# A change to a kernel

A Trainium2 kernel in raw Bass. Each change is traced through the code before it is run; then its result is given, and at the end why.

## The inputs

From the reference program:

~~~python
kernel_name = 'mk_perceiver_d1_seqx_r8_c32f46'
~~~

The reference program's inputs, by name, type and shape:

~~~text
x: float32 [128, 32, 128]
ctx_1024: float32 [128, 257, 128]
mask_Bx1x1xS2_if1: int32 [128, 1, 1, 257]
L0_xattn_Wq: float32 [128, 128]
L0_xattn_bq: float32 [128]
L0_xattn_Wk: float32 [128, 128]
L0_xattn_bk: float32 [128]
L0_xattn_Wv: float32 [128, 128]
L0_xattn_bv: float32 [128]
L0_xattn_Wo: float32 [128, 128]
L0_xattn_bo: float32 [128]
L0_attn_W_qkv: float32 [128, 384]
L0_attn_b_qkv: float32 [384]
L0_attn_W_out: float32 [128, 128]
L0_attn_b_out: float32 [128]
L0_ffn_router_w: float32 [4, 128, 4]
L0_ffn_router_b: float32 [4, 4]
L0_ffn_ln_g: float32 [4, 4, 128]
L0_ffn_ln_b: float32 [4, 4, 128]
L0_ffn_w1: float32 [4, 4, 128, 512]
L0_ffn_b1: float32 [4, 4, 512]
L0_ffn_w2: float32 [4, 4, 512, 128]
L0_ffn_b2: float32 [4, 4, 128]
~~~

## The kernel

This version passes the check below. Parts that the changes do not touch are left out, as marked.

~~~python
import struct
from contextlib import ExitStack
import concourse.bass as bass
from concourse import mybir
F32 = mybir.dt.float32
F16 = mybir.dt.float16
I32 = mybir.dt.int32
ALU = mybir.AluOpType
ACT = mybir.ActivationFunctionType
AX = mybir.AxisListType
P = 128
D = 128
H = 16
DH = D // H
G = 4
GH = H // G
GD = GH * DH
SQ = 32
# ... lines 19 to 22 left out
def wait(eng, sem, value):
    if not isinstance(value, int) or value > 0:
        eng.wait_ge(sem, value)
# ... lines 26 to 42 left out
RSTD_STEPS = 12
def inverse_deviation(dve, seed, rstd, work, tmp, var, done, base):
    newton(dve, rstd, work, tmp, done, emit_rstd(dve, seed, rstd, work, var, done, base))
    dve.wait_ge(done, base + RSTD_STEPS)
def build(nc, x, ctx, mask, Wq, bq, Wk, bk, Wv, bv, Wo, bo, W_qkv, b_qkv, W_out, b_out,
          router_w, router_b, ln_g, ln_b, w1, b1, w2, b2, out):
    B, _, _ = x.shape
    SK = ctx.shape[1]
    KM = SK - 1
    KC = KM // P
    T = B * SQ
    NT = T // P
    PB = P // SQ
# ... lines 56 to 61 left out
    with ExitStack() as whole:
        def sb(scope, name, shape, dt):
            return scope.enter_context(nc.sbuf_tensor(name, shape, dt))
        def sem(name):
            return whole.enter_context(nc.semaphore(name))
        pair = [whole.enter_context(nc.psum_tensor(f"pair{i}", [P, 1024], F32)) for i in range(4)]
        bank = [pair[i // 2][:, 512 * (i % 2):512 * (i % 2) + 512] for i in range(8)]
        xs = sb(whole, "xs", [P, NT, D], F32)
        ident = sb(whole, "ident", [P, P], F32)
        ident16 = sb(whole, "ident16", [P, P], F16)
        seed = sb(whole, "seed", [P, 2, NT], I32)
# ... lines 73 to 79 left out
        CW = 16 * (4 + 2 * GH)
        boutR = sb(whole, "boutR", [P, D], F32)
        st2 = sb(whole, "st2", [P, NT, 6], F32)
        c_w, c_st = sem("c_w"), sem("c_st")
        PARTS = 3
        NROW = PARTS * GD
        NB4 = 4 * PB
        mv2 = sb(whole, "mv2", [P, NT, 2], F32)
        rs2, rw2, rt2, nb2 = (sb(whole, f"rs2_{i}", [P, NT], F32) for i in range(4))
        xm = sb(whole, "xm", [P, 4, D], F32)
        xmT = sb(whole, "xmT", [P, 4 * P], F32)
# ... lines 91 to 97 stand in the diff
        k2_d = nc.dram_tensor("k2_parts_dram", [2, G, GD, PARTS, 4 * P], F16, kind="Internal").ap()
        v2_d = nc.dram_tensor("v2_dram", [2, NB4, SQ, D], F32, kind="Internal").ap()
        c_ln, c_xm = sem("c_ln"), sem("c_xm")
        c_xT, c_xTc, c_pq, c_pv = sem("c_xT"), sem("c_xTc"), sem("c_pq"), sem("c_pv")
        c_hi, c_lo, c_vn = sem("c_hi"), sem("c_lo"), sem("c_vn")
# ... lines 103 to 107 left out
        def blocks_first(t):
            return t.rearrange("p (b q) -> p q b", q=SQ)
# ... lines 110 to 124 left out
        def place_queries_keys(sp, m2):
            rows = DH * PARTS
# ... lines 127 to 137 left out
        KROW, SROW = NROW + 1, NROW + 2
# ... lines 139 to 221 left out
        RB, TB = pair[0], pair[1]
        WB, OB, MB = bank[4:6], bank[6], bank[7]
        OW = 2 * H * DE
        LB = OB[:, OW:OW + G * PB]
# ... lines 226 to 911 left out
        L, E, _, F = w1.shape
        FC = F // P
        LE = L * E
        SHIFT = 2
        w1p = sb(whole, "w1p", [P, LE + SHIFT, 2, F], F16)
        w2p = sb(whole, "w2p", [P, LE + SHIFT, 2, FC, D], F16)
        w1f = w1p[:, :, :, :].rearrange("p x s f -> p (x s f)").bitcast(F32).rearrange("p (x f) -> p x f", f=F)
        w2f = w2p[:, :, :, :, :].rearrange("p x s c h -> p (x s c h)").bitcast(F32).rearrange("p (x f) -> p x f", f=F)
        rwf = sb(whole, "rwf", [P, L, E], F32)
        rows = sb(whole, "rows", [P, P], F32)
# ... lines 922 to 927 stand in the diff
            qkh = [qkh[0], [sb(S, f"qkh1{k}", [P, 4 * P], F16) for k in range(2)]]
            qkl = [qkl[0], [sb(S, f"qkl1{k}", [P, 4 * P], F16) for k in range(2)]]
            vn = [vn[0], sb(S, "vn1", [P, 4, D], F32)]
            Q2 = [Q2[0], sb(S, "Q2_1", [NROW, G, GH, SQ, NB4], F16)]
            K2 = [K2[0], sb(S, "K2_1", [NROW, G, 4 * P], F16)]
            V2 = [V2[0], sb(S, "V2_1", [P, NB4, G, GD], F32)]
            dif = [sb(S, f"dif{i}", [P, PB, G, SQ], F32) for i in range(2)]
            mx2 = [sb(S, f"mx2_{i}", [P, PB, G], F32) for i in range(2)]
            sm2 = [sb(S, f"sm2_{i}", [P, PB, G], F32) for i in range(4)]
            rc2 = [sb(S, f"rc2_{i}", [P, PB, G], F32) for i in range(4)]
            pr = [sb(S, f"pr{i}", [P, PB, G, SQ], F32) for i in range(4)]
            pT = [sb(S, f"pT{i}", [P, PB * P], F32) for i in range(2)]
# ... lines 940 to 945 stand in the diff
            c_tr, c_trc, c_o, c_oc, c_on, c_oT, c_y, c_yr = (sem("c_tr"), sem("c_trc"), sem("c_o"), sem("c_oc"),
                                                             sem("c_on"), sem("c_oT"), sem("c_y"), sem("c_yr"))
            WRN = 16 * 2 * PARTS
            class Step:
                def __init__(self, it, c):
                    self.it, self.c, self.s = it, c, 2 * it + c
                def block(self, k):
                    b = Tokens4(self.it, self.c + k)
                    return b if not isinstance(b.n, int) or 0 <= b.n < NBLK else None
                def fresh(self, k):
                    b = self.block(k)
                    return b if b and not (isinstance(b.n, int) and b.n == 0) else None
# ... lines 958 to 979 left out
            with nc.Block() as block:
                @block.sync
                def _(sp):
                    sp.wait_ge(c_pool, 1)
                    sp.dma_start(rows[0:LE, :], ln_g.rearrange("l e h -> (l e) h")).then_inc(e_row, 16)
                    sp.dma_start(rows[32:32 + LE, :], ln_b.rearrange("l e h -> (l e) h")).then_inc(e_row, 16)
                    sp.dma_start(rows[64:64 + LE * FC, :], b1.rearrange("l e (c f) -> (l e c) f", f=P)).then_inc(e_row, 16)
                    sp.dma_start(rwf[:, :, :], router_w.rearrange("l h e -> h l e")).then_inc(e_small, 16)
                    sp.dma_start(rbR[:, :, :].rearrange("p l e -> p (l e)"),
                                 router_b.rearrange("(a l) e -> a (l e)", a=1).broadcast_to((P, LE))).then_inc(e_small, 16)
                    for r in (0, 32):
                        sp.dma_start(b2f[r:r + LE, :], b2.rearrange("l e h -> (l e) h")).then_inc(e_small, 16)
                    w1_rows = w1.rearrange("l e h f -> h (l e) f")
                    w2_rows = w2.rearrange("l e (c f) h -> f (l e c) h", f=P)
                    def step(st):
                        f, new = st.block(2), st.fresh(2)
                        v = st.fresh(1)
                        if v:
                            wait(sp, c_o, 4 * (v.n - 1))
                            sp.wait_ge(c_pool, 3)
                            sp.wait_ge(c_vw[v.m2], 16 * (v.d2 + 1))
                            place_values(sp, v.m2)
                        if new:
                            for k in range(2):
                                write_queries_keys(sp, f.n, f.d2, f.m2, k)
                            write_values(sp, f.n, f.m2)
                            sp.wait_ge(c_pool, 3)
                            sp.wait_ge(c_wr[f.m2], WRN * (f.d2 + 1))
                            wait(sp, c_s, 4 * f.n - 4)
                            place_queries_keys(sp, f.m2)
                        if f:
                            n = LE // NBLK
                            own = bass.ds(n * f.n + SHIFT, n)
                            sp.dma_start(w1f[:, own, :], w1_rows[:, bass.ds(n * f.n, n), :]).then_inc(e_w, 16)
                            sp.dma_start(w2f[:, own, :].rearrange("p x (c h) -> p (x c) h", c=FC),
                                         w2_rows[:, bass.ds(FC * n * f.n, FC * n), :]).then_inc(e_w, 16)
                    blocks(step)(sp)
                    sp.wait_ge(e_row, 48)
                    sp.wait_ge(e_small, 64)
                    sp.wait_ge(e_w, 16 * 2 * NBLK)
# ... lines 1020 to 1025 stand in the diff
                    def step(st):
                        f = st.block(2)
                        for w in range(4):
                            sc, nm, tr, pv, ot, y = side_by_side(st, w)
                            if f and w == 0:
                                pool.wait_ge(c_wm, 3)
                                wait(pool, c_on, GH * (4 * st.s - 1))
                                pool.wait_ge(c_xm, 4 * f.n + 4)
                                blk = bass.ds(4 * f.n, 4)
                                pool.tensor_tensor(xs[:, blk, :], xs[:, blk, :], boutR[:, :].unsqueeze(1).broadcast_to((P, 4, D)),
                                                   ALU.add).then_inc(c_bias, 1)
                            if pv is not None:
                                i, r = (w + 1) % 2, (w - 1) % 4
                                pool.wait_ge(c_rc, pv + 1)
                                pool.wait_ge(c_oc, pv + 1)
                                pool.wait_ge(c_bias, f.n + 1 if f else NBLK)
                                wait(pool, c_oT, pv - 1)
                                for h in range(GH):
                                    own = slice(SQ * h, SQ * (h + 1))
                                    pool.tensor_tensor(on2[i][own, :, :, :], of[i][own, :, :, h, :],
# ... lines 1046 to 1051 stand in the diff
                    def step(st):
# ... lines 1053 to 1058 stand in the diff
                            if f and w in (1, 2):
                                k = w - 1
                                act.wait_ge(c_pq, 2 * f.n + w)
                                wait(act, c_wr[f.m2], WRN * f.d2)
# ... lines 1063 to 1066 left out
                                act.activation(out, src, ACT.Identity, bias=bqk_c[:, k:k + 1]).then_inc(c_hi, 1)
                            if f and w == 3:
                                act.wait_ge(c_pv, f.n + 1)
                                wait(act, c_vw[f.m2], 16 * f.d2)
                                act.activation(vn[f.m2][:, :, :], bank[0][:, :].rearrange("p (t c) -> p t c", t=4),
                                               ACT.Copy).then_inc(c_vn, 1)
                            if w == 3 and st.block(3):
# ... lines 1074 to 1077 left out
                                for k in range(4):
                                    t = bass.ds(4 * b.n + k, 1)
                                    act.activation(xm[:, k, :], xs[:, t, :].rearrange("p a c -> p (a c)"), ACT.Identity,
                                                   scale=rs2[:, t], bias=nb2[:, t]).then_inc(c_xm, 1)
# ... lines 1082 to 1091 left out
                            if sc is not None:
                                i = (w + 2) % 4
                                act.wait_ge(c_dif, sc + 1)
                                wait(act, c_tr, sc - 3)
                                act.activation(pr[i][:, :, :, :], dif[w % 2][:, :, :, :], ACT.Exp).then_inc(c_exp, 1)
                    blocks(step)(act)
                @block.vector
                def _(dve):
                    def prepare():
                        dve.wait_ge(c_st, NT)
                        dve.bn_aggr(mv2[:, NT - 1, :], st2[:, NT - 1, :]).then_inc(c_ln, 1)
                        dve.wait_ge(c_ln, NT + RSTD_STEPS + 1)
# ... lines 1104 to 1113 stand in the diff
                                dve.wait_ge(c_s, sc + 1)
                                dve.tensor_reduce(mx2[i][:, :, :], sv, AX.X, ALU.max).then_inc(c_mx, 1)
                                dve.wait_ge(c_mx, sc + 1)
                                wait(dve, c_exp, sc - 1)
                                dve.tensor_tensor(dif[i][:, :, :, :], sv, mx2[i][:, :, :].unsqueeze(3).broadcast_to((P, PB, G, SQ)),
                                                  ALU.subtract).then_inc(c_dif, 1)
# ... lines 1120 to 1133 left out
                            if ot is not None:
                                dve.wait_ge(c_on, GH * (ot + 1))
                                wait(dve, c_y, ot - 1)
                                dve.transpose(out=oT2[w % 2][:, :, :].rearrange("p b q -> p (b q)"),
                                              in_=on2[w % 2][:, :, :, :].rearrange("p b g d -> p (b g d)")).then_inc(c_oT, 1)
                            if y is not None:
                                dve.wait_ge(c_y, y + 1)
                                dve.wait_ge(c_bias, (st.block(0) if w == 3 else st.block(-1)).n + 1)
                                dve.tensor_tensor(xs[:, bass.ds(y, 1), :], bank[7][:, 0:D].unsqueeze(1),
                                                  xs[:, bass.ds(y, 1), :], ALU.add).then_inc(c_yr, 1)
                                dve.wait_ge(c_yr, y + 1)
# ... lines 1145 to 1156 stand in the diff
                                if w == 2:
                                    pe.wait_ge(c_qk[m], 16 * (GH + 1) * (bl.d2 + 1))
                                wait(pe, c_dif, sc - 1)
                                t = (w + 2) % 4
                                for b in range(PB):
                                    for g in range(G):
                                        last = pe.matmul(bank[2 + w % 2][:, (b * G + g) * SQ:(b * G + g + 1) * SQ],
                                                         Q2[m][:, g, :, :, t * PB + b].rearrange("k h q -> k (h q)"),
                                                         K2[m][:, g, (t * PB + b) * SQ:(t * PB + b + 1) * SQ], start=True, stop=True)
                                last.then_inc(c_s, 1)
                            if f and w == 0:
                                wait(pe, c_vn, f.n)
                                pe.wait_ge(c_xm, 4 * f.n + 4)
                                for k in range(4):
                                    last = pe.transpose(bank[0][:, k * P:(k + 1) * P], xm[:, k, :], ident[:, :])
# ... lines 1172 to 1176 left out
                            if f and w == 3:
                                for k in range(4):
                                    last = pe.matmul(bank[0][:, k * D:(k + 1) * D], xmT[:, k * P:(k + 1) * P], Wqkv[:, 2 * D:E3],
                                                     start=True, stop=True)
                                last.then_inc(c_pv, 1)
                            if tr is not None:
                                pe.wait_ge(c_exp, tr + 1)
                                wait(pe, c_trc, tr - 1)
                                for b in range(PB):
                                    last = pe.transpose(bank[4 + w % 2][:, b * P:(b + 1) * P],
# ... lines 1187 to 1193 left out
                            if pv is not None:
                                bl = st.block((w - 1) // 4)
# ... lines 1196 to 1199 left out
                                wait(pe, c_oc, pv)
                                t = (w - 1) % 4
                                for b in range(PB):
                                    last = pe.matmul(bank[6][:, b * P:(b + 1) * P],
                                                     pT[(w + 1) % 2][:, b * P:(b + 1) * P],
# ... lines 1205 to 1328 stand in the diff
            mv4 = [sb(S, f"mv4_{i}", [P, 4, 2], F32) for i in range(2)]
            rs4 = [sb(S, f"rs4_{i}", [P, 4], F32) for i in range(2)]
            rw4 = [sb(S, f"rw4_{i}", [P, 4], F32) for i in range(2)]
            rt4, sd4 = (sb(S, f"rt4_{i}", [P, 4], F32) for i in range(2))
# ... lines 1333 to 1335 left out
            lg, lc, sL, z, th, sel, sel2, rank = (sb(S, n, [P, 4, E], F32)
# ... lines 1337 to 1339 left out
            gt, ge = (sb(S, n, [P, 4, E, E], F32) for n in ("gt", "ge"))
# ... lines 1341 to 1348 left out
            LNS = 8 + RSTD_STEPS
# ... lines 1350 to 1353 left out
            RSTEPS = 14
# ... lines 1355 to 1408 left out
            with nc.Block() as block:
                @block.sync
                def _(sp):
                    for b in range(NBLK):
                        sp.wait_ge(d_acc, ACC0 + 4 * E * (LAST + b + 1))
                        sp.dma_start(out_tiles[:, 4 * b:4 * b + 4, :], hs[:, 4 * b:4 * b + 4, :]).then_inc(o_out, 16)
                    sp.wait_ge(o_out, 16 * NBLK)
                @block.gpsimd
                def _(pool):
                    def unit(u, v, f, third, e, final):
                        if u:
                            h = FC // 2
                            pool.wait_ge(d_hi, 2 * u.n + 1)
                            wait(pool, d_y, u.n - 1)
                            pool.tensor_tensor(gl[u.m2][:, 0:h, :], gf[u.m2][:, 0:h, :], gh[u.m2][:, 0:h, :],
                                               ALU.subtract).then_inc(d_loP, 1)
                    steps(pool, unit)
                @block.scalar
                def _(act):
                    def unit(u, v, f, third, e, final):
                        if u:
                            for c in range(FC):
                                act.wait_ge(d_h, FC * u.n + c + 1)
                                if c == 0:
                                    wait(act, d_loP, u.n - 1)
                                    wait(act, d_loD, u.n - 1)
                                act.activation(gf[u.m2][:, c, :], hb[c][:, :], ACT.Gelu, scale=1.0 / WS,
                                               bias=b1c[:, u.step.expert(u.e), c]).then_inc(d_g, 1)
                                if c % 2 == 1:
                                    wait(act, d_y, u.n - 1)
                                    act.wait_ge(d_g, FC * u.n + c + 1)
                                    act.activation(gh[u.m2][:, c - 1:c + 1, :], gf[u.m2][:, c - 1:c + 1, :],
                                                   ACT.Copy).then_inc(d_hi, 1)
                        if f and e == 1:
                            act.wait_ge(d_xT, f.n + 1)
                            wait(act, d_h, FC * E * (f.n - 1))
                            act.activation(xh[f.m2][:, :], tbk[:, :], ACT.Copy).then_inc(d_xh, 1)
# ... lines 1446 to 1451 stand in the diff
                    def deviations(f):
                        base = LNS * f.n
                        mv, rs, rw = mv4[f.m2], rs4[f.m2], rw4[f.m2]
                        dve.wait_ge(d_acc, 4 * E * f.n + 4 * E)
                        for k in range(4):
                            dve.bn_stats(st4[:, k, :], hs[:, f.tile(k), :].rearrange("p a c -> p (a c)")).then_inc(d_ln, 1)
                        dve.wait_ge(d_ln, base + 4)
                        dve.memset(turn[:, :], 0.0)
                        for k in range(4):
                            dve.bn_aggr(mv[:, k, :], st4[:, k, :]).then_inc(d_ln, 1)
                        dve.wait_ge(d_ln, base + 8)
                        inverse_deviation(dve, seed, rs[:, :], rw[:, :], rt4[:, :], mv[:, :, 1], d_ln, base + 8)
                    def normalise(f, final):
                        mv, rs = mv4[f.m2], rs4[f.m2]
                        dve.wait_ge(d_ln, LNS * f.n + LNS)
                        wait(dve, d_xT, f.n)
                        for k in range(4):
                            dve.tensor_scalar(xc[:, k, :], hs[:, f.tile(k), :].rearrange("p a c -> p (a c)"),
                                              mv[:, k, 0:1], rs[:, k:k + 1], ALU.subtract, ALU.mult).then_inc(d_x, 1)
                        if final:
# ... lines 1472 to 1477 stand in the diff
                        wait(dve, d_y, u.n - 1)
                        dve.scalar_tensor_tensor(gl[u.m2][:, h:FC, :], gf[u.m2][:, h:FC, :], 1.0, gh[u.m2][:, h:FC, :],
                                                 ALU.mult, ALU.subtract).then_inc(d_loD, 1)
                    def combine(v, final):
                        dve.wait_ge(d_y, v.n + 1)
                        dve.wait_ge(d_acc, 4 * v.n + ACC0)
                        dve.wait_ge(d_comb, v.step.n + 1)
                        if final and v.e == 0:
                            due = v.step.n - LAST + 2
                            dve.wait_ge(d_sum, min(due, NBLK) if isinstance(due, int) else due)
                        for k in range(4):
                            t = hs[:, v.step.tile(k), :].rearrange("p a c -> p (a c)")
                            dve.scalar_tensor_tensor(t, yb[v.m2][:, k * D:(k + 1) * D], comb[v.step.m2][:, k, v.e:v.e + 1],
                                                     t, ALU.mult, ALU.add).then_inc(d_acc, 1)
                    def route(f):
                        base = RSTEPS * f.n
# ... lines 1494 to 1496 left out
                        own = lambda t: t[:, :, :].unsqueeze(3).broadcast_to((P, 4, E, E))
# ... lines 1498 to 1515 left out
                        dve.tensor_reduce(rank[:, :, :], gt[:, :, :, :], AX.X, ALU.add).then_inc(d_r, 1)
                        dve.wait_ge(d_r, base + 10)
                        dve.tensor_scalar(sel[:, :, :], rank[:, :, :], 1.5, None, ALU.is_lt).then_inc(d_r, 1)
                        dve.wait_ge(d_r, base + 11)
                        dve.tensor_tensor(sL[:, :, :], sel[:, :, :], lg[:, :, :], ALU.mult).then_inc(d_r, 1)
                        dve.wait_ge(d_r, base + 12)
                        dve.tensor_reduce(top[:, :], sL[:, :, :], AX.X, ALU.add).then_inc(d_r, 1)
                        dve.wait_ge(d_r, base + 13)
                        dve.scalar_tensor_tensor(z[:, :, :], wide(top[:, :]), -0.5, lg[:, :, :], ALU.mult, ALU.add).then_inc(d_r, 1)
                    def unit(u, v, f, third, e, final):
                        if f and e == 0:
# ... lines 1527 to 1539 stand in the diff
                            combine(v, final)
                        if f and e == 3:
                            dve.tensor_scalar(sel2[:, :, :], sel[:, :, :], 0.5 / WS, None, ALU.mult).then_inc(d_comb2, 1)
                            dve.wait_ge(d_comb2, f.n + 1)
                            dve.wait_ge(d_th, f.n + 1)
                            dve.scalar_tensor_tensor(comb[f.m2][:, :, :], th[:, :, :], 1.0, sel2[:, :, :],
                                                     ALU.add, ALU.mult).then_inc(d_comb, 1)
                    steps(dve, unit, low_weights, lead=True)
                @block.tensor
                def _(pe):
                    def hidden(u):
# ... lines 1551 to 1553 left out
                        for c in range(FC):
                            wait(pe, d_g, FC * (u.n - 1) + c + 1)
                            for k, part in enumerate((0, 0, 1)):
                                last = pe.matmul(hb[c][:, :], w1p[:, u.step.expert(u.e), part, c * P:(c + 1) * P].rearrange("p a f -> p (a f)"),
                                                 x[k][u.step.m2][:, :], start=(k == 0), stop=(k == 2))
                            last.then_inc(d_h, 1)
                    def outputs(v):
                        wait(pe, d_acc, 4 * v.n + (ACC0 - 4))
                        le = v.step.expert(v.e)
# ... lines 1563 to 1565 left out
                        for c in range(FC):
# ... lines 1567 to 1570 left out
                            for t in range(4):
                                for k, part in enumerate((0, 1, 0)):
                                    g = (gh, gh, gl)[k][v.m2]
                                    last = pe.matmul(yb[v.m2][:, t * D:(t + 1) * D], g[:, c, t * P:(t + 1) * P],
# ... lines 1575 to 1577 left out
                    def unit(u, v, f, third, e, final):
                        if u:
                            hidden(u)
                        if f and e == 1:
                            pe.wait_ge(d_x, 4 * f.n + 4)
                            wait(pe, d_xl, f.n)
                            for k in range(4):
                                last = pe.transpose(tbk[:, k * P:(k + 1) * P], xc[:, k, :], ident[:, :])
# ... lines 1586 to 1621 left out
~~~

## The check

Each version is built for the chip and then run in the instruction-level simulator with its race detector on. The run must end, and the outputs must be finite and agree with the reference within bounds. A version can fail by a data race, a semaphore race, a deadlock, NaN or inf, wrong values, a read of memory that it has not written, or a refusal by the build. The simulator fills memory that was never written with NaN and refuses most reads of bytes that still belong to an earlier tile. The race detector takes semaphore waits and drains, with what follows from them, as order. Queue order serves between TensorE's matmuls and transposes, except in the row-tile case below; on another engine it does not order a compute instruction's write after an earlier compute instruction's read, whatever the distance. It also counts as data races, when nothing orders them, two engines on one PSUM bank and 32-partition quadrant, reads included; two matmuls from different row tiles of one tiling mode into one bank and quadrant; and two Pool instructions in which different Q7 cores both read or both write the same 16 partitions, the cores being counted from each operand's start partition. A wait on an engine's compute instruction covers its earlier compute instructions. Most reads of SBUF or PSUM bytes last written under another tensor's name are refused, padding included.

## Change 1, to the kernel above

~~~diff
--- before.py
+++ after.py
@@ -91,7 +91,8 @@
         qkh = [[sb(whole, f"qkh0{k}", [P, 4 * P], F16) for k in range(2)]]
         qkl = [[sb(whole, f"qkl0{k}", [P, 4 * P], F16) for k in range(2)]]
         vn = [sb(whole, "vn0", [P, 4, D], F32)]
-        Q2 = [sb(whole, "Q2_0", [NROW, G, GH, SQ, NB4], F16)]
+        hs = sb(whole, "hs", [P, NT, D], F32)
+        Q2 = [hs[0:NROW, :, :].rearrange("p t c -> p (t c)").bitcast(F16).rearrange("p (g h q b) -> p g h q b", g=G, h=GH, q=SQ)]
         K2 = [sb(whole, "K2_0", [NROW, G, 4 * P], F16)]
         V2 = [sb(whole, "V2_0", [P, NB4, G, GD], F32)]
         q2_d = nc.dram_tensor("q2_parts_dram", [2, G, GD, PARTS, 4 * P], F16, kind="Internal").ap()
@@ -922,6 +923,45 @@
         b2f = sb(whole, "b2f", [P, D], F32)
         rbR = sb(whole, "rbR", [P, L, E], F32)
         e_row, e_small, e_w = sem("e_row"), sem("e_small"), sem("e_w")
+        NSTEP = L * (NT // 4)
+        WS = 64.0
+        rwp = sb(whole, "rwp", [P, 2, L, E], F16)
+        b2p = sb(whole, "b2p", [P, D], F16)
+        pick = sb(whole, "pick", [P, LE, P], F16)
+        b1c = sb(whole, "b1c", [P, LE, FC], F32)
+        srw = sb(whole, "srw", [P, L, E], F32)
+        lower = sb(whole, "lower", [P, E, E], F32)
+        gain = sb(whole, "gain", [P, LE], F32)
+        e_h1, e_h2, e_lo1, e_lo2 = sem("e_h1"), sem("e_h2"), sem("e_lo1"), sem("e_lo2")
+        def high_weights(act, le):
+            x, own = bass.ds(le, 1), bass.ds(le + SHIFT, 1)
+            wait(act, e_lo1, le - SHIFT + 1)
+            act.activation(w1p[:, x, 0, :].rearrange("p a f -> p (a f)"), w1f[:, own, :].rearrange("p a f -> p (a f)"),
+                           ACT.Copy, scale=gain[:, x]).then_inc(e_h1, 1)
+            wait(act, e_lo2, le - SHIFT + 1)
+            act.activation(w2p[:, x, 0, :, :].rearrange("p a c h -> p (a c h)"), w2f[:, own, :].rearrange("p a f -> p (a f)"),
+                           ACT.Copy, scale=WS).then_inc(e_h2, 1)
+        def low_weights(dve, le):
+            x, own = bass.ds(le, 1), bass.ds(le + SHIFT, 1)
+            dve.wait_ge(e_h1, le + 1)
+            dve.scalar_tensor_tensor(w1p[:, x, 1, :].rearrange("p a f -> p (a f)"), w1f[:, own, :].rearrange("p a f -> p (a f)"),
+                                     gain[:, x], w1p[:, x, 0, :].rearrange("p a f -> p (a f)"),
+                                     ALU.mult, ALU.subtract).then_inc(e_lo1, 1)
+            dve.wait_ge(e_h2, le + 1)
+            dve.scalar_tensor_tensor(w2p[:, x, 1, :, :].rearrange("p a c h -> p (a c h)"), w2f[:, own, :].rearrange("p a f -> p (a f)"),
+                                     WS, w2p[:, x, 0, :, :].rearrange("p a c h -> p (a c h)"),
+                                     ALU.mult, ALU.subtract).then_inc(e_lo2, 1)
+        nb3 = sb(whole, "nb3", [P, NT], F32)
+        mv3 = sb(whole, "mv3", [P, NT, 2], F32)
+        rs3, rw3, rt3 = (sb(whole, f"rs3_{i}", [P, NT], F32) for i in range(3))
+        HEAD, FIRST_HS = 24, 8
+        e_fill, e_pick = sem("e_fill"), sem("e_pick")
+        e_T, e_cols, e_gain, e_b1, e_srw = sem("e_T"), sem("e_cols"), sem("e_gain"), sem("e_b1"), sem("e_srw")
+        e_rwh, e_b2, e_ln = sem("e_rwh"), sem("e_b2"), sem("e_ln")
+        d_acc = sem("d_acc")
+        def attended(act, t):
+            act.activation(hs[:, t, :], xs[:, t, :], ACT.Identity, scale=rs3[:, t:t + 1],
+                           bias=nb3[:, t:t + 1]).then_inc(d_acc, E)
         with ExitStack() as S:
             E3 = 3 * D
             NBLK = NT // 4
@@ -940,6 +980,12 @@
             of = [sb(S, f"of{i}", [P, PB, G, GH, DH], F32) for i in range(2)]
             on2 = [sb(S, f"on2_{i}", [P, PB, G, DH], F32) for i in range(2)]
             oT2 = [sb(S, f"oT2_{i}", [P, PB, SQ], F32) for i in range(2)]
+            b2t = sb(S, "b2t", [P, D], F16)
+            ones32 = sb(S, "ones32", [P, P], F32)
+            cols = sb(S, "cols", [P, P], F32)
+            lnbd = sb(S, "lnbd", [P, LE, LE], F32)
+            b1r = sb(S, "b1r", [LE, F], F32)
+            WLOAD = 16 * 2 * NBLK
             c_pool, c_bias = sem("c_pool"), sem("c_bias")
             c_s, c_mx, c_dif, c_exp, c_sum, c_rc = (sem("c_s"), sem("c_mx"), sem("c_dif"), sem("c_exp"),
                                                            sem("c_sum"), sem("c_rc"))
@@ -1020,6 +1066,13 @@
                 @block.gpsimd
                 def _(pool):
                     pool.memset(rows[:, :], 0.0).then_inc(c_pool, 1)
+                    pool.memset(ones32[:, :], 1.0).then_inc(e_fill, 1)
+                    pool.memset(lnbd[:, :, :], 0.0).then_inc(e_fill, 1)
+                    pool.memset(b2p[:, :], 0.0).then_inc(e_fill, 1)
+                    pool.memset(lower[:, :, :], 0.0).then_inc(e_fill, 1)
+                    pool.wait_ge(e_fill, 4)
+                    for e in range(1, E):
+                        pool.memset(lower[:, e, 0:e], 1.0).then_inc(e_fill, 1)
                     pool.wait_ge(c_xm, 8)
                     pool.memset(Q2[1][:, :, :, :, :].rearrange("p g h q b -> p (g h q b)").bitcast(F32), 0.0).then_inc(c_pool, 1)
                     pool.memset(V2[1][:, :, :, :], 0.0).then_inc(c_pool, 1)
@@ -1046,6 +1099,13 @@
                                                        rc2[r][own, :, :].unsqueeze(3).broadcast_to((SQ, PB, G, DH)),
                                                        ALU.mult).then_inc(c_on, 1)
                     pool.wait_ge(c_pool, 3)
+                    pool.memset(pick[:, :, :], 0.0).then_inc(e_pick, 1)
+                    for r in (0, 32):
+                        pool.wait_ge(e_pick, 1 + r // 32)
+                        pool.affine_select(out=pick[:, :, :], in_=pick[:, :, :], compare_op=ALU.not_equal, fill=1.0,
+                                           base=-r, pattern=[[-1, LE], [0, P]], channel_multiplier=1).then_inc(e_pick, 1)
+                    pool.wait_ge(e_pick, 3)
+                    pool.wait_ge(e_fill, E + 3)
                     blocks(step)(pool)
                 @block.scalar
                 def _(act):
@@ -1053,6 +1113,24 @@
                         f = st.fresh(2)
                         for w in range(4):
                             sc, nm, tr, pv, ot, y = side_by_side(st, w)
+                            last = (st.s, w) if isinstance(st.s, int) else None
+                            if last == (0, 0):
+                                act.wait_ge(e_small, 64)
+                                act.activation(rwp[:, 0, :, :], rwf[:, :, :], ACT.Copy, scale=WS).then_inc(e_rwh, 1)
+                            if last in ((6, 3), (7, 0)):
+                                act.wait_ge(e_gain, 1)
+                                act.wait_ge(e_w, WLOAD)
+                                high_weights(act, (6, 7).index(last[0]))
+                            if last == (NBLK, 1):
+                                act.wait_ge(c_s, HEAD + 4)
+                                act.wait_ge(e_ln, HEAD + RSTD_STEPS + 1)
+                                for t in range(FIRST_HS):
+                                    attended(act, t)
+                            if last in ((NBLK, 1), (NBLK, 2)):
+                                high_weights(act, 1 + w)
+                            if last == (NBLK, 3):
+                                act.wait_ge(e_b1, LE)
+                                act.activation(b1r[:, :], bank[1][0:LE, 0:F], ACT.Copy).then_inc(e_cols, 1)
                             if f and w == 0:
                                 act.wait_ge(c_xT, f.n + 1)
                                 act.activation(xmT[:, :], bank[0][:, :], ACT.Copy).then_inc(c_xTc, 1)
@@ -1104,10 +1182,42 @@
                         late = slice(EARLY, NT)
                         inverse_deviation(dve, seed, rs2[:, late], rw2[:, late], rt2[:, late], mv2[:, late, 1], c_ln, NT + RSTD_STEPS + 1)
                         dve.scalar_tensor_tensor(nb2[:, late], mv2[:, late, 0], -1.0, rs2[:, late], ALU.mult, ALU.mult).then_inc(c_ln, 1)
+                    def constants():
+                        dve.wait_ge(e_T, 1)
+                        dve.tensor_copy(cols[:, :], bank[7][:, D:2 * D]).then_inc(e_cols, 1)
+                        dve.wait_ge(e_srw, 1)
+                        dve.tensor_copy(srw[:, :, :].rearrange("p l e -> p (l e)"), bank[7][:, 2 * D:2 * D + LE]).then_inc(e_cols, 1)
+                        dve.wait_ge(e_cols, 2)
+                        dve.tensor_scalar(gain[:, :], cols[:, 0:LE], WS, None, ALU.mult).then_inc(e_gain, 1)
+                        dve.wait_ge(e_fill, E + 3)
+                        dve.tensor_copy(lnbd[:, :, :].rearrange("p x m -> p (x m)")[:, 0:LE * LE:LE + 1], cols[:, 32:32 + LE]).then_inc(e_cols, 1)
+                        low = slice(32, 32 + LE)
+                        dve.tensor_scalar(b2p[0:LE, :], b2f[0:LE, :], WS, None, ALU.mult)
+                        dve.tensor_scalar(b2t[low, :], b2f[low, :], WS, None, ALU.mult).then_inc(e_b2, 1)
+                        dve.wait_ge(e_b2, 1)
+                        dve.scalar_tensor_tensor(b2p[low, :], b2f[low, :], WS, b2t[low, :], ALU.mult, ALU.subtract)
+                        dve.wait_ge(e_rwh, 1)
+                        dve.scalar_tensor_tensor(rwp[:, 1, :, :], rwf[:, :, :], WS, rwp[:, 0, :, :], ALU.mult, ALU.subtract)
                     def step(st):
                         f = st.fresh(2)
                         for w in range(4):
                             sc, nm, tr, pv, ot, y = side_by_side(st, w)
+                            last = (st.s, w) if isinstance(st.s, int) else None
+                            if last == (0, 0):
+                                constants()
+                            if last in ((7, 2), (7, 3)):
+                                dve.wait_ge(c_st, NT + HEAD)
+                                for t in range((w - 2) * HEAD // 2, (w - 1) * HEAD // 2):
+                                    dve.bn_aggr(mv3[:, t, :], st2[:, t, :]).then_inc(e_ln, 1)
+                            if last == (NBLK, 0):
+                                a = slice(0, HEAD)
+                                dve.wait_ge(e_ln, HEAD)
+                                inverse_deviation(dve, seed, rs3[:, a], rw3[:, a], rt3[:, a], mv3[:, a, 1], e_ln, HEAD)
+                                dve.scalar_tensor_tensor(nb3[:, a], mv3[:, a, 0], -1.0, rs3[:, a], ALU.mult, ALU.mult).then_inc(e_ln, 1)
+                            if last in ((7, 3), (NBLK, 1), (NBLK, 2), (NBLK, 3)):
+                                le = w % 4 if last[0] == NBLK else 0
+                                dve.wait_ge(e_b1, le + 1)
+                                low_weights(dve, le)
                             if sc is not None:
                                 i = w % 2
                                 sv = bank[2 + i][:, :].rearrange("p (b g k) -> p b g k", b=PB, g=G)
@@ -1145,12 +1255,26 @@
                                 dve.bn_stats(st2[:, bass.ds(y, 1), :].rearrange("p a s -> p (a s)"),
                                              xs[:, bass.ds(y, 1), :].rearrange("p a c -> p (a c)")).then_inc(c_st, 1)
                     blocks(step, prepare)(dve)
+                    dve.wait_ge(e_T, 2)
+                    dve.tensor_tensor(b1c[:, :, :].rearrange("p x c -> p c x"),
+                                      bank[0][:, 0:FC * LE].rearrange("p (c x) -> p c x", c=FC),
+                                      cols[:, 64:64 + LE * FC].rearrange("p (x c) -> p c x", c=FC), ALU.add)
                 @block.tensor
                 def _(pe):
                     def step(st):
                         f = st.fresh(2)
                         for w in range(4):
                             sc, nm, tr, pv, ot, y = side_by_side(st, w)
+                            last = (st.s, w) if isinstance(st.s, int) else None
+                            if last == (0, 0):
+                                pe.wait_ge(e_row, 48)
+                                pe.wait_ge(e_small, 64)
+                                pe.wait_ge(e_fill, 1)
+                                pe.transpose(bank[7][:, D:2 * D], rows[:, :], ident[:, :]).then_inc(e_T, 1)
+                                pe.matmul(bank[7][:, 2 * D:2 * D + LE], ones32[:, :], rwf[:, :, :].rearrange("p l e -> p (l e)"),
+                                          start=True, stop=True).then_inc(e_srw, 1)
+                            if last == (0, 3):
+                                pe.wait_ge(e_cols, 3)
                             if sc is not None:
                                 bl = st.block((w + 2) // 4)
                                 m = bl.m2
@@ -1205,124 +1329,20 @@
                                                      V2[m][:, t * PB + b, :, :].rearrange("k g c -> k (g c)"),
                                                      start=True, stop=True)
                                 last.then_inc(c_o, 1)
+                            if last in BIAS1:
+                                pe.wait_ge(e_w, WLOAD)
+                                pe.wait_ge(e_cols, 3)
+                                pe.wait_ge(c_lo, 2 * NBLK)
+                                for le in range(*BIAS1[last]):
+                                    pe.matmul(bank[1][0:LE, 0:F], lnbd[:, le, :], w1f[:, le + SHIFT, :], start=(le == 0),
+                                              stop=(le == LE - 1)).then_inc(e_b1, 1)
+                    BIAS1 = {(6, 2): (0, 1), (6, 3): (1, 2), (7, 0): (2, 3), (7, 1): (3, 4), (7, 2): (4, 6), (7, 3): (6, 8),
+                             (8, 0): (8, 10), (8, 1): (10, 12), (8, 2): (12, 14), (8, 3): (14, 16)}
                     blocks(step)(pe)
-        NSTEP = L * NBLK
-        WS = 64.0
-        moe = whole.enter_context(ExitStack())
-        hs = sb(moe, "hs", [P, NT, D], F32)
-        rwp = sb(moe, "rwp", [P, 2, L, E], F16)
-        b2p = sb(moe, "b2p", [P, D], F16)
-        pick = sb(moe, "pick", [P, LE, P], F16)
-        b1c = sb(moe, "b1c", [P, LE, FC], F32)
-        srw = sb(moe, "srw", [P, L, E], F32)
-        lower = sb(moe, "lower", [P, E, E], F32)
-        gain = sb(moe, "gain", [P, LE], F32)
-        e_h1, e_h2, e_lo1, e_lo2 = sem("e_h1"), sem("e_h2"), sem("e_lo1"), sem("e_lo2")
-        def high_weights(act, le):
-            x, own = bass.ds(le, 1), bass.ds(le + SHIFT, 1)
-            wait(act, e_lo1, le - SHIFT + 1)
-            act.activation(w1p[:, x, 0, :].rearrange("p a f -> p (a f)"), w1f[:, own, :].rearrange("p a f -> p (a f)"),
-                           ACT.Copy, scale=gain[:, x]).then_inc(e_h1, 1)
-            wait(act, e_lo2, le - SHIFT + 1)
-            act.activation(w2p[:, x, 0, :, :].rearrange("p a c h -> p (a c h)"), w2f[:, own, :].rearrange("p a f -> p (a f)"),
-                           ACT.Copy, scale=WS).then_inc(e_h2, 1)
-        def low_weights(dve, le):
-            x, own = bass.ds(le, 1), bass.ds(le + SHIFT, 1)
-            dve.wait_ge(e_h1, le + 1)
-            dve.scalar_tensor_tensor(w1p[:, x, 1, :].rearrange("p a f -> p (a f)"), w1f[:, own, :].rearrange("p a f -> p (a f)"),
-                                     gain[:, x], w1p[:, x, 0, :].rearrange("p a f -> p (a f)"),
-                                     ALU.mult, ALU.subtract).then_inc(e_lo1, 1)
-            dve.wait_ge(e_h2, le + 1)
-            dve.scalar_tensor_tensor(w2p[:, x, 1, :, :].rearrange("p a c h -> p (a c h)"), w2f[:, own, :].rearrange("p a f -> p (a f)"),
-                                     WS, w2p[:, x, 0, :, :].rearrange("p a c h -> p (a c h)"),
-                                     ALU.mult, ALU.subtract).then_inc(e_lo2, 1)
-        with ExitStack() as S:
-            b2t = sb(S, "b2t", [P, D], F16)
-            ones32 = sb(S, "ones32", [P, P], F32)
-            cols = sb(S, "cols", [P, P], F32)
-            lnbd = sb(S, "lnbd", [P, LE, P], F32)
-            b1r = sb(S, "b1r", [P, F], F32)
-            nb3 = sb(S, "nb3", [P, NT], F32)
-            mv3 = sb(S, "mv3", [P, NT, 2], F32)
-            rs3, rw3, rt3 = (sb(S, f"rs3_{i}", [P, NT], F32) for i in range(3))
-            e_fill, e_pick = sem("e_fill"), sem("e_pick")
-            e_T, e_cols, e_gain, e_b1, e_srw = sem("e_T"), sem("e_cols"), sem("e_gain"), sem("e_b1"), sem("e_srw")
-            e_rwh, e_b2, e_ln = sem("e_rwh"), sem("e_b2"), sem("e_ln")
-            d_acc = sem("d_acc")
-            with nc.Block() as block:
-                @block.gpsimd
-                def _(pool):
-                    pool.memset(ones32[:, :], 1.0).then_inc(e_fill, 1)
-                    pool.memset(lnbd[:, :, :], 0.0).then_inc(e_fill, 1)
-                    pool.memset(pick[:, :, :], 0.0).then_inc(e_fill, 1)
-                    pool.memset(b2p[:, :], 0.0).then_inc(e_fill, 1)
-                    pool.memset(lower[:, :, :], 0.0).then_inc(e_fill, 1)
-                    pool.wait_ge(e_fill, 5)
-                    for e in range(1, E):
-                        pool.memset(lower[:, e, 0:e], 1.0).then_inc(e_fill, 1)
-                    for r in (0, 32):
-                        pool.affine_select(out=pick[:, :, :], in_=pick[:, :, :], compare_op=ALU.not_equal, fill=1.0,
-                                           base=-r, pattern=[[-1, LE], [0, P]], channel_multiplier=1).then_inc(e_pick, 1)
-                        pool.wait_ge(e_pick, 1 + r // 32)
-                @block.scalar
-                def _(act):
-                    act.activation(rwp[:, 0, :, :], rwf[:, :, :], ACT.Copy, scale=WS).then_inc(e_rwh, 1)
-                    act.wait_ge(e_gain, 1)
-                    for e in range(E):
-                        high_weights(act, e)
-                    act.wait_ge(e_ln, NT + RSTD_STEPS + 1)
-                    for t in range(NT // 2):
-                        act.activation(hs[:, t, :], xs[:, t, :], ACT.Identity, scale=rs3[:, t:t + 1],
-                                       bias=nb3[:, t:t + 1]).then_inc(d_acc, E)
-                @block.vector
-                def _(dve):
-                    dve.wait_ge(e_T, 1)
-                    dve.tensor_copy(cols[:, :], bank[0][:, 0:P]).then_inc(e_cols, 1)
-                    dve.wait_ge(e_cols, 1)
-                    dve.tensor_scalar(gain[:, :], cols[:, 0:LE], WS, None, ALU.mult).then_inc(e_gain, 1)
-                    dve.wait_ge(e_fill, 2)
-                    dve.tensor_copy(lnbd[:, :, :].rearrange("p x m -> p (x m)")[:, 0:LE * P:P + 1], cols[:, 32:32 + LE]).then_inc(e_cols, 1)
-                    dve.wait_ge(c_st, 2 * NT)
-                    for t in range(NT):
-                        dve.bn_aggr(mv3[:, t, :], st2[:, t, :]).then_inc(e_ln, 1)
-                    dve.wait_ge(e_ln, NT)
-                    inverse_deviation(dve, seed, rs3[:, :], rw3[:, :], rt3[:, :], mv3[:, :, 1], e_ln, NT)
-                    dve.scalar_tensor_tensor(nb3[:, :], mv3[:, :, 0], -1.0, rs3[:, :], ALU.mult, ALU.mult).then_inc(e_ln, 1)
-                    dve.wait_ge(e_fill, E + 4)
-                    dve.wait_ge(e_rwh, 1)
-                    low = slice(32, 32 + LE)
-                    dve.tensor_scalar(b2p[0:LE, :], b2f[0:LE, :], WS, None, ALU.mult)
-                    dve.tensor_scalar(b2t[low, :], b2f[low, :], WS, None, ALU.mult).then_inc(e_b2, 1)
-                    dve.wait_ge(e_b2, 1)
-                    dve.scalar_tensor_tensor(b2p[low, :], b2f[low, :], WS, b2t[low, :], ALU.mult, ALU.subtract)
-                    dve.scalar_tensor_tensor(rwp[:, 1, :, :], rwf[:, :, :], WS, rwp[:, 0, :, :], ALU.mult, ALU.subtract)
-                    dve.wait_ge(e_srw, 1)
-                    dve.tensor_copy(srw[:, :, :].rearrange("p l e -> p (l e)"), bank[1][:, 0:LE])
-                    for e in range(E):
-                        dve.wait_ge(e_b1, e + 1)
-                        low_weights(dve, e)
-                    for t in range(NT // 2, NT):
-                        dve.tensor_scalar(hs[:, t, :], xs[:, t, :], mv3[:, t, 0:1], rs3[:, t:t + 1],
-                                          ALU.subtract, ALU.mult).then_inc(d_acc, E)
-                    dve.wait_ge(e_b1, LE)
-                    dve.tensor_copy(b1r[:, :], bank[2][:, 0:F]).then_inc(e_cols, 1)
-                    dve.wait_ge(e_T, 2)
-                    dve.tensor_tensor(b1c[:, :, :].rearrange("p x c -> p c x"),
-                                      bank[3][:, :].rearrange("p (c x) -> p c x", c=FC)[:, :, 0:LE],
-                                      cols[:, 64:64 + LE * FC].rearrange("p (x c) -> p c x", c=FC), ALU.add)
-                @block.tensor
-                def _(pe):
-                    pe.transpose(bank[0][:, 0:P], rows[:, :], ident[:, :]).then_inc(e_T, 1)
-                    pe.wait_ge(e_fill, 1)
-                    pe.matmul(bank[1][:, 0:LE], ones32[:, :], rwf[:, :, :].rearrange("p l e -> p (l e)"), start=True, stop=True
-                              ).then_inc(e_srw, 1)
-                    pe.wait_ge(e_cols, 2)
-                    for le in range(LE):
-                        pe.matmul(bank[2][:, 0:F], lnbd[:, le, :], w1f[:, le + SHIFT, :], start=(le == 0),
-                                  stop=(le == LE - 1)).then_inc(e_b1, 1)
-                    pe.wait_ge(e_cols, 3)
+                    pe.wait_ge(e_cols, 4)
+                    pe.wait_ge(c_vn, NBLK)
                     for c in range(FC):
-                        last = pe.transpose(bank[3][:, c * P:(c + 1) * P], b1r[:, c * P:(c + 1) * P], ident[:, :])
+                        last = pe.transpose(bank[0][:, c * LE:(c + 1) * LE], b1r[:, c * P:(c + 1) * P], ident[0:LE, 0:LE])
                     last.then_inc(e_T, 1)
         with ExitStack() as S:
             st4 = sb(S, "st4", [P, 4, 6], F32)
@@ -1446,6 +1466,8 @@
                         if f and e == 3:
                             act.wait_ge(d_r, RSTEPS * (f.n + 1))
                             act.activation(th[:, :, :], z[:, :, :], ACT.Tanh).then_inc(d_th, 1)
+                    for t in range(FIRST_HS, HEAD):
+                        attended(act, t)
                     steps(act, unit, high_weights)
                 @block.vector
                 def _(dve):
@@ -1472,6 +1494,17 @@
                             blk = bass.ds(4 * f.block, 4)
                             dve.wait_ge(d_x, 4 * f.n + 4)
                             dve.tensor_tensor(hs[:, blk, :], hs[:, blk, :], xs[:, blk, :], ALU.add).then_inc(d_sum, 1)
+                    def attended_late():
+                        b = slice(HEAD, NT)
+                        done = HEAD + RSTD_STEPS + 1
+                        for t in range(HEAD, NT):
+                            dve.bn_aggr(mv3[:, t, :], st2[:, t, :]).then_inc(e_ln, 1)
+                        dve.wait_ge(e_ln, done + NT - HEAD)
+                        inverse_deviation(dve, seed, rs3[:, b], rw3[:, b], rt3[:, b], mv3[:, b, 1], e_ln, done + NT - HEAD)
+                        dve.wait_ge(d_acc, E * HEAD)
+                        for t in range(HEAD, NT):
+                            dve.tensor_scalar(hs[:, t, :], xs[:, t, :], mv3[:, t, 0:1], rs3[:, t:t + 1],
+                                              ALU.subtract, ALU.mult).then_inc(d_acc, E)
                     def low_half(u):
                         h = FC // 2
                         dve.wait_ge(d_hi, 2 * u.n + 2)
@@ -1527,13 +1560,16 @@
                             if not u:
                                 deviations(f)
                             normalise(f, final)
-                        if third and e == 1:
+                        if third and e == 1 and u:
                             deviations(third)
-                        if u:
-                            low_half(u)
                         if f and e == 1:
                             dve.wait_ge(d_xh, f.n + 1)
                             dve.tensor_tensor(xl[f.m2][:, :], tbk[:, :], xh[f.m2][:, :], ALU.subtract).then_inc(d_xl, 1)
+                        if third and e == 1 and not u:
+                            deviations(third)
+                            attended_late()
+                        if u:
+                            low_half(u)
                         if f and e == 2:
                             route(f)
                         if v:
~~~

### Trace

1. Hunks in order.
 - 91: `hs` becomes a whole-kernel tensor and `Q2[0]` an F16 view of partitions 0..95 of it.
 - 922: weight helpers, constants, `mv3/rs3/nb3`, semaphores and `attended` move up; HEAD=24, FIRST_HS=8.
 - 940: `b2t, ones32, cols, lnbd, b1r` move into the attention scope; `lnbd` narrows to [P,LE,LE], `b1r` to [LE,F].
 - 1020/1046: Pool fills (`e_fill`) and `pick` (`e_pick`).
 - 1053: ACT work keyed on `last`.
 - 1104: DVE `constants()`, bn_aggr, deviations and low weights, also keyed on `last`.
 - 1145: final DVE `b1c`; PE transpose and matmul into bank[7] at (0,0).
 - 1205: PE `BIAS1` matmuls into bank[1]; the separate preparation block goes.
 - 1446/1472/1527: remaining `attended` tiles, `attended_late`, reordered DVE work.

2. Sizes of the alias. NB4 = 4·PB = 16, so Q2[0] holds 4·4·32·16 = 8192 F16, 16384 B per partition. Block numbers in `BIAS1` and HEAD give NBLK=8, NT=32, so hs holds 32·128·4 = 16384 B. The shapes agree. The 16 KiB of the old Q2_0 is reused, so this pair does not add space. The full SBUF total cannot be formed from the printed lines.

3. Step numbering. PE takes `sc` from `st.block((w + 2) // 4)` with tile `(w+2)%4`, and DVE's `c_bias` wait takes y's block as block 0 at w=3, otherwise block -1. With block(0).n = s, the last y (block 7, tile 3) falls at (8,2), which fits a last key of (8,3). Step 0 must have an integer s: at w=0 its `pv` would otherwise address block -1, since `block` returns a non-integer n unfiltered. Steps 6 to 8 have f.n ≥ 8 and must also be integer. The keys (0,0) and 6..8 are therefore reached.

4. Does `attended` overwrite Q2[0] too soon? At (8,1), t=0..7 covers bytes 0..4095, the g=0 part. ACT has `act.wait_ge(c_s, HEAD + 4)` = 28, meaning blocks 0..6 are scored. Block 6 is the last user of m2=0, and PE waited its placing DMAs through `c_qk[m]`. No block 8 exists. The line `c_s, HEAD + 4` closes it. The wait `e_ln` ≥ 24+12+1 = 37 matches 24 bn_aggr, 12 steps and one nb3.

5. Fill counts. Four memsets, then E-1 = 7 more, give 11 = `E + 3`. `pick` has one memset and two selects, with waits 1, 2 and 3; these match. All counts close.

6. First instructions in bank[7]. PE at (0,0):
 `pe.transpose(bank[7][:, D:2 * D], rows[:, :], ident[:, :]).then_inc(e_T, 1)`
 `pe.matmul(bank[7][:, 2 * D:2 * D + LE], ones32[:, :], ...).then_inc(e_srw, 1)`
 No wait stands between them. DVE runs `dve.wait_ge(e_T, 1)`, then `dve.tensor_copy(cols[:, :], bank[7][:, D:2 * D])`, then `dve.wait_ge(e_srw, 1)`. Is the first DVE copy ordered with the PE matmul? `e_T` = 1 releases the copy once the transpose completes. The matmul is later than that increment, and it waits on nothing from DVE. The copy precedes DVE's `e_srw` wait. Neither side orders the other.

7. Are the locations in conflict? Columns 128..255 and 256..271 are disjoint, but both lie in the 512-column bank[7], on all 128 partitions and hence all four quadrants. The Trainium skill's PSUM page says a TensorE write and a VectorE read of one bank and quadrant collide even on disjoint columns, and tells authors to guard by bank and quadrant. The removed code used bank[0] for the transpose and bank[1] for the sum, so the old order sufficed. The check counts this pair as a data race. PE's `e_cols` ≥ 3 wait comes only at (0,3), too late for this matmul. The suspicion stands.

8. Operands of these instructions: `rows` is covered by `e_row` 48, `rwf` by `e_small` 64, `ones32` by `e_fill` 1. DVE's reads of `b2f` inherit `e_small` through PE's wait before `e_T`. These close.

9. `e_cols` counts: cols 1, srw 2, lnbd 3, b1r 4. PE's later waits of 3 and 4 match.

10. PE's use of the name `last`. The step sets `last = (st.s, w)`, but the same function has `last = pe.matmul(...)` in the `sc` loop and again in the `pv` loop. The test `if last in BIAS1:` comes after `last.then_inc(c_o, 1)`. What does it see at (6,2)? `sc` is block 7 tile 0 and `pv` is block 6 tile 1, so `last` is an instruction. The same holds through (8,0), where `pv` is block 7 tile 3. Those entries, le 0..9, are skipped if the object merely fails to match; how it hashes is not shown.

11. Consequence. At most the entries (8,1), (8,2) and (8,3) run, giving at most 6 increments of `e_b1`. ACT waits `act.wait_ge(e_b1, LE)` = 16 at (8,3), and DVE waits 1 already at (7,3). The wait for 16 can never be met, so the run cannot end. ACT's and DVE's `step` keep the tuple in the printed lines, so their waits are issued.

12. Remaining places, briefly. DVE at (7,2) waits `c_st` ≥ 56. By then block 5 and three tiles of block 6 are done, so that is reachable. The final transposes put FC pieces of [LE,128] through `ident[0:LE, 0:LE]`, which is a consistent shape. `attended_late` waits `d_acc` ≥ E·24, fed by ACT's 8 + 16 tiles. Those counts agree.

13. Weighing. Two faults were found. The stuck `e_b1` wait is certain, but is met only in the epilogue, from step 7. The bank[7] pair is unordered on every schedule and is met at step 0, long before the stall. The forecast is a data race: DVE's copy of the transposed rows against PE's router-sum matmul in the same PSUM bank. The main alternative is the later hang.

Verdict before the run: it fails with a data race (chance of passing: 3 in 100).

### Result

The version failed with a data race.

~~~text
PsumBankConflict: PSUM bank conflict (core 0): DVE READ(pair3) and the earlier PE WRITE(pair3) both use PSUM bank 7, partitions 0-31, and nothing orders them: the earlier instruction is PE instruction #5890 and engine DVE is only synchronized with PE instructions through #5889.
Prior Instruction I-15473 :  PE Matmult out=[dt.float32@pair3_set+768:[[1024, 128], [1, 16]]] in=[dt.float32@rwf_set:[[16, 128], [1, 16]], dt.float32@ones32_set:[[128, 128], [1, 128]]] start_tensor_calc=True stop_tensor_calc=True tile_size=(128, 128) tile_position=(0, 0)  update:S[e_srw]++1
Current Instruction I-14718 : DVE TensorCopy wait:S[e_T]>=1 out=[dt.float32@cols_set:[[128, 128], [1, 128]]] in=[dt.float32@pair3_set+640:[[1024, 128], [1, 128]]]  update:S[e_cols]++1
~~~

## Trying a fix

Steps 6 and 7 found it: PE #5890, the `e_srw` matmul at pair3+768, against DVE's `cols` copy, synchronized only through #5889, the `e_T` transpose. DVE must wait `e_srw` first. The overwritten PE key `last` of steps 10 and 11 is mended too, since it blocks `e_b1`.

~~~diff
--- before.py
+++ after.py
@@ -1185,6 +1185,6 @@
                     def constants():
                         dve.wait_ge(e_T, 1)
+                        dve.wait_ge(e_srw, 1)
                         dve.tensor_copy(cols[:, :], bank[7][:, D:2 * D]).then_inc(e_cols, 1)
-                        dve.wait_ge(e_srw, 1)
                         dve.tensor_copy(srw[:, :, :].rearrange("p l e -> p (l e)"), bank[7][:, 2 * D:2 * D + LE]).then_inc(e_cols, 1)
                         dve.wait_ge(e_cols, 2)
@@ -1266,6 +1266,6 @@
                         for w in range(4):
                             sc, nm, tr, pv, ot, y = side_by_side(st, w)
-                            last = (st.s, w) if isinstance(st.s, int) else None
-                            if last == (0, 0):
+                            key = (st.s, w) if isinstance(st.s, int) else None
+                            if key == (0, 0):
                                 pe.wait_ge(e_row, 48)
                                 pe.wait_ge(e_small, 64)
@@ -1274,5 +1274,5 @@
                                 pe.matmul(bank[7][:, 2 * D:2 * D + LE], ones32[:, :], rwf[:, :, :].rearrange("p l e -> p (l e)"),
                                           start=True, stop=True).then_inc(e_srw, 1)
-                            if last == (0, 3):
+                            if key == (0, 3):
                                 pe.wait_ge(e_cols, 3)
                             if sc is not None:
@@ -1330,9 +1330,9 @@
                                                      start=True, stop=True)
                                 last.then_inc(c_o, 1)
-                            if last in BIAS1:
+                            if key in BIAS1:
                                 pe.wait_ge(e_w, WLOAD)
                                 pe.wait_ge(e_cols, 3)
                                 pe.wait_ge(c_lo, 2 * NBLK)
-                                for le in range(*BIAS1[last]):
+                                for le in range(*BIAS1[key]):
                                     pe.matmul(bank[1][0:LE, 0:F], lnbd[:, le, :], w1f[:, le + SHIFT, :], start=(le == 0),
                                               stop=(le == LE - 1)).then_inc(e_b1, 1)
~~~

The matmul follows the transpose on PE and waits on nothing from DVE, so waiting `e_srw` before both copies orders bank 7 without a cycle. With `key` kept apart, `BIAS1` issues all 16 `e_b1` increments, so ACT's wait for `LE` can end. The new risk is that the bias matmuls and the epilogue now run for the first time; their printed counts agree, but the SBUF total and the left-out step helpers stay unseen. A pass is likelier than not. Chance of passing: 77 in 100.

The patched version passed the check.

The run confirms that both waits before the first copy satisfy the detector and that the version with all hunks ends with right values; it was not run on a chip. The moved wait cures the conflict and gives up only the forbidden overlap of copy and matmul. PE could instead have waited `e_cols` ≥ 1 before its matmul. The rename to `key` was not tested alone, so its hunks are not proven needed.

## Why change 1 failed

The deciding rule stands in the check's statement and in the Trainium skill's PSUM page: two engines on one bank and quadrant conflict, whatever the columns. The former code put the transpose in `bank[0]` and the sum in `bank[1]`, which kept them apart, so `e_T` alone was enough for the first copy.

A chip is exposed too: the skill page has the overlap raise `PSUM_COLLISION`, with wrong data read, on disjoint columns as well. Whether the two overlap in time on a chip was not run.

The trace in hindsight. The forecast was right, and steps 6 and 7 decided it. Step 5 gives wrong figures: it takes `E` as 8, which no printed line gives. The removed `for e in range(E): high_weights(act, e)` became le 0 to 3, which points to `E` = 4, so 3 more memsets and a sum of 7. The wait `E + 3` matches for any `E`, so its conclusion holds. Steps 10 and 11 named a second fault, `last` overwritten in PE's `step`. The first run stopped before it and the patched version removes it, so the stall was never run. Steps 3 and 10 rest partly on left-out lines, `blocks` and `side_by_side`, and step 10 says that how the object hashes is not shown. The message shows that the two instructions at (0,0) were issued, which settles that part of step 3.

To carry over. When work that had separate PSUM banks is packed into one, check that any two accesses by different engines to one bank and 32-partition quadrant, reads included, are ordered one way or the other, whatever columns they touch. Here either DVE's copy waits for the matmul, or the matmul waits for the copy.
